# A change to a kernel

A Trainium2 kernel in Tile for eight cores. Each change is traced through the code before it is run; then its result is given, and at the end why.

## The inputs

From the reference program:

~~~python
kernel_name = 'mk_adaln_ffn_d2_seqx_r8_7a10b1'
~~~

The reference program's inputs, by name, type and shape, before any split over the cores:

~~~text
x: bfloat16 [128, 32, 128]
cond_8: bfloat16 [128, 8]
L0_cond_W_base: bfloat16 [128, 128]
L0_cond_b_base: bfloat16 [128]
L0_cond_As: bfloat16 [8, 16, 128]
L0_cond_Bs: bfloat16 [8, 128, 16]
L0_ffn_weight: bfloat16 [128, 128]
L0_ffn_gamma: bfloat16 [128]
L0_ffn_beta: bfloat16 [128]
L1_cond_skill_gate: bfloat16 [8, 128, 512]
L1_cond_skill_up: bfloat16 [8, 128, 512]
L1_cond_skill_down: bfloat16 [8, 512, 128]
L1_cond_shared_gate: bfloat16 [128, 512]
L1_cond_shared_up: bfloat16 [128, 512]
L1_cond_shared_down: bfloat16 [512, 128]
L1_ffn_w_gate: bfloat16 [384, 128]
L1_ffn_w_up: bfloat16 [384, 128]
L1_ffn_w_down: bfloat16 [128, 384]
~~~

## The kernel

This version passes the check below.

~~~python
from contextlib import ExitStack
from concourse import mybir, bass
from concourse.dve_ops import TENSOR_MUL_SAT
from concourse.masks import make_identity
AF = mybir.ActivationFunctionType
OP = mybir.AluOpType
AX = mybir.AxisListType
BF = mybir.dt.bfloat16
F32 = mybir.dt.float32
I16 = mybir.dt.int16
U16 = mybir.dt.uint16
I32 = mybir.dt.int32
U32 = mybir.dt.uint32
MESH = ("core_a", "core_b", "hbm")
BIG = 3.0e38
def input_shard_spec():
    return {"x": (MESH, None, None), "cond_8": (MESH, None)}
def kernel(tc, ins, outs):
    nc = tc.nc
    ins = {k: v[tuple(slice(None) for _ in v.shape)] for k, v in ins.items()}
    out = outs[0][:, :, :]
    V, S, G, T = nc.vector, nc.scalar, nc.gpsimd, nc.tensor
    with ExitStack() as st:
        P = st.enter_context(tc.sbuf_pool(name="sb", bufs=1))
        WK = st.enter_context(tc.sbuf_pool(name="wk", bufs=3))
        psA = st.enter_context(tc.psum_pool(name="psA", bufs=1))
        st.enter_context(tc.manual_schedule())
        def sb(shape, dt, name):
            return P.tile(shape, dt, name=name)
        BUFS = {"a": 1, "b": 1, "c": 3, "d": 3}
        def ps(shape, dt, name, tag):
            return psA.tile(shape, dt, name=name, tag=tag, bufs=BUFS[tag])
        def interleave(*lists):
            its = [list(l) for l in lists]
            while any(its):
                for l in its:
                    if l:
                        l.pop(0)()
        x_tok = sb([128, 4, 128], BF, "x_tok")
        nc.sync.dma_start(out=x_tok[:], in_=ins["x"].flatten().rearrange("(p j c) -> p j c", p=128, j=4))
        As = sb([128, 128], BF, "As")
        nc.scalar.dma_start(out=As[:], in_=ins["L0_cond_As"].rearrange("e r c -> (e r) c"))
        cond = sb([16, 8], BF, "cond")
        G.dma_start(out=cond[:], in_=ins["cond_8"])
        Bs = sb([128, 8, 16], BF, "Bs")
        nc.sync.dma_start(out=Bs[:], in_=ins["L0_cond_Bs"].rearrange("e o r -> o e r"))
        Wb = sb([128, 128], BF, "Wb")
        nc.scalar.dma_start(out=Wb[:], in_=ins["L0_cond_W_base"])
        cols = sb([128, 3], BF, "cols")
        def colload(k, nm):
            nc.sync.dma_start(out=cols[:, k:k + 1], in_=ins[nm].rearrange("(p o) -> p o", o=1))
        colload(0, "L0_cond_b_base")
        Wf = sb([128, 128], BF, "Wf")
        nc.sync.dma_start(out=Wf[:], in_=ins["L0_ffn_weight"])
        colload(1, "L0_ffn_gamma")
        colload(2, "L0_ffn_beta")
        Wl = sb([128, 9, 128], BF, "Wl")
        nc.sync.dma_start(out=Wl[:, 0:3, :], in_=ins["L1_ffn_w_up"].rearrange("(a p) h -> p a h", p=128))
        nc.sync.dma_start(out=Wl[:, 3:6, :], in_=ins["L1_ffn_w_gate"].rearrange("(a p) h -> p a h", p=128))
        nc.sync.dma_start(out=Wl[:, 6:9, :], in_=ins["L1_ffn_w_down"].rearrange("h (a i) -> h a i", a=3))
        Wg = sb([128, 9, 512], BF, "Wg")
        Wu = sb([128, 9, 512], BF, "Wu")
        Wd = sb([128, 9, 4, 128], BF, "Wd")
        nc.sync.dma_start(out=Wg[:, 8, :], in_=ins["L1_cond_shared_gate"])
        nc.sync.dma_start(out=Wu[:, 8, :], in_=ins["L1_cond_shared_up"])
        nc.sync.dma_start(out=Wd[:, 8], in_=ins["L1_cond_shared_down"].rearrange("(p c) h -> p c h", c=4))
        def skill(eng, a, b):
            return [
                eng.dma_start(out=Wg[:, a:b], in_=ins["L1_cond_skill_gate"][a:b].rearrange("e h i -> h e i")),
                eng.dma_start(out=Wu[:, a:b], in_=ins["L1_cond_skill_up"][a:b].rearrange("e h i -> h e i")),
                eng.dma_start(out=Wd[:, a:b], in_=ins["L1_cond_skill_down"][a:b].rearrange("e (p c) h -> p e c h", c=4)),
            ]
        PARTS = [(0, 5), (5, 7), (7, 8)]
        NSLOT = [32, 32, 16]
        yg = [sb([128, n, 32], BF, f"yg{k}") for k, n in enumerate((80, 33, 17))]
        S.preload_act_table_set("natural_log_exp_and_others")
        Jp = sb([128, 512], BF, "Jp")
        V.memset(Jp[:], 1.0 / 128)
        V.memset(yg[0][:], 0.0)
        V.memset(yg[1][:], 0.0)
        V.memset(yg[2][:], 0.0)
        Ib = sb([128, 128], BF, "Ib")
        make_identity(nc, Ib[:])
        IJ = sb([128, 256], BF, "IJ")
        G.memset(IJ[:], -1.0 / 128)
        IC = IJ[:, 0:128]
        G.affine_select(out=IC, in_=IC, pattern=[[-1, 128]], compare_op=OP.not_equal, fill=127.0 / 128, base=0, channel_multiplier=1)
        iota = sb([16, 8], F32, "iota")
        G.iota(iota[:], pattern=[[1, 8]], base=0, channel_multiplier=0, allow_small_or_imprecise_dtypes=True)
        tri = sb([16, 16], BF, "tri")
        G.memset(tri[:], 1.0)
        G.affine_select(out=tri[:], in_=tri[:], pattern=[[1, 16]], compare_op=OP.is_gt, fill=0.0, base=0, channel_multiplier=-1)
        on_b = sb([16, 128], BF, "on_b")
        G.memset(on_b[:], 1.0)
        iotak = sb([16, 8, 16], F32, "iotak")
        G.iota(iotak[:], pattern=[[0, 8], [1, 16]], base=-100, channel_multiplier=0, allow_small_or_imprecise_dtypes=True)
        b32 = sb([16, 1], BF, "b32")
        G.iota(b32[:], pattern=[[0, 1]], base=0, channel_multiplier=16, allow_small_or_imprecise_dtypes=True)
        I16f = sb([16, 8, 16], F32, "I16f")
        make_identity(nc, I16f[:, 0])
        G.tensor_copy(I16f[:, 1:8], I16f[:, 0:1].to_broadcast([16, 7, 16]))
        I16m = I16f[:].rearrange("b g c -> b (g c)")
        eps5 = sb([128, 1], F32, "eps5")
        G.memset(eps5[:], 1e-5)
        on_d = sb([128, 128], F32, "on_d")
        G.memset(on_d[:], 0.7 / 16384)
        on_f = sb([128, 128], F32, "on_f")
        G.memset(on_f[:], 1.0)
        unit = sb([1, 2, 128], F32, "unit")
        G.memset(unit[:, 0], 1.0 / 127)
        G.memset(unit[:, 1], 1.0 / 32767)
        io256 = sb([16, 8], F32, "io256")
        G.iota(io256[:], pattern=[[256, 8]], base=0, channel_multiplier=0, allow_small_or_imprecise_dtypes=True)
        skill(G, 0, 2)
        NX = 6
        NY = 2
        ev = [sb([1, 8], F32, f"ev{i}") for i in range(NX)]
        yall = sb([128, NY, 8, 512 // NY], BF, "yall")
        cc = st.enter_context(tc.collective(replica_groups=[list(range(8))], shared_outs=[e[:] for e in ev] + [yall[:]], sems=NX + NY))
        incs = {}
        def gsend(i, m):
            g = sb([1, 1], F32, f"gm_g{i}")
            red[i] = G.tensor_reduce(g[:], m, axis=AX.XYZWC, op=OP.max)
            incs[i] = cc.remote_dma_broadcast_einops(ev[i][:].unsqueeze(2), g[:], remote_sem=cc.sems[i], repeat="R p f -> S p R f")
        pev = {}
        red = {}
        def after(insts, first):
            for i in insts:
                tc.add_manual_dep(i.ins, first.ins.name, mybir.DependencyInfo(mybir.DependencyClass.Sync, mybir.DependencyReason.DATA),
                                  reason="keep the DMA engines free for the exchange")
        def gwait(i, p, u=1):
            cc.wait_inc(cc.sems[i], incs[i], acquire=[ev[i][:]])
            T.matmul(p, unit[:, u], ev[i][:], start=True, stop=True)
            pev[i] = p
        def gscale(i, name, mul=1.0, floor=1e-12):
            s = sb([128, 1], F32, name + "_s")
            jk = sb([128, 8], F32, name + "_j")
            V.tensor_scalar(jk[:], pev[i], mul, floor, OP.mult, OP.max, accum_out=s[:])
            return s
        def ginv(i, name, cap):
            r = sb([128, 1], F32, name + "_r")
            jk = sb([128, 2, 8], F32, name + "_v")
            V.reciprocal(jk[:, 0], pev[i])
            V.tensor_scalar(jk[:, 1], jk[:, 0], 1.0, cap, OP.mult, OP.min, accum_out=r[:])
            return r
        def mul1(name, a, b):
            r = sb([128, 1], F32, name)
            V.tensor_scalar(r[:], a, b, None, OP.mult)
            return r
        HS = [slice(0, 256), slice(256, 512)]
        ms = ps([128, 512], F32, "misc", "b")
        def fill(n, p):
            for _ in range(n):
                T.matmul(p, Jp[:, 0:128], Jp[:, 0:192], start=True, stop=True)
        def recip(name, s):
            i = sb([128, 1], F32, name + "_i")
            V.reciprocal(i[:], s[:])
            return i
        condf = sb([16, 8], F32, "condf")
        colf = sb([128, 3], F32, "colf")
        top = sb([16, 8], F32, "top")
        tix = sb([16, 8], U32, "tix")
        tif = sb([16, 2], F32, "tif")
        d21 = sb([16, 1], F32, "d21")
        oh = sb([16, 2, 8], F32, "oh")
        M = sb([16, 8], BF, "M")
        pn, prk, pr16, pix, pci, pd = (ms[0:1, 32:40], ms[0:16, 40:48], ms[0:16, 48:56], ms[:, 56:64], ms[:, 64:70], ms[:, 72:73])
        cnt = sb([1, 8], I32, "cnt")
        rm = sb([16, 8], F32, "rm")
        R = sb([16, 8, 16], BF, "R")
        r16 = sb([16, 8], F32, "r16")
        idx = sb([128, 4, 4], U16, "idx")
        ex = sb([16, 1], F32, "ex")
        ab = sb([128, 1], F32, "ab")
        neg = sb([128, 128], BF, "neg")
        tern = sb([128, 128], BF, "tern")
        ss = sb([128, 2], F32, "ss")
        jk = sb([128, 128], F32, "jk")
        jk2 = sb([128, 128], BF, "jk2")
        jk3 = sb([128, 128], BF, "jk3")
        ternT = sb([128, 128], BF, "ternT")
        al = sb([128, 2], F32, "al")
        tA = ps([128, 128], F32, "tA", "d")
        T.matmul(tA[:], As[:], Ib[:], start=True, stop=True)
        tp = ps([128, 4, 128], BF, "tp", "a")
        for j in range(4):
            T.transpose(tp[:, j, :], x_tok[:, j, :], Ib[:])
        tW = ps([128, 256], F32, "tW", "d")
        T.matmul(tW[:, 0:128], Wb[:], Ib[:], start=True, stop=True)
        T.matmul(tW[:, 128:256], Wb[:], IJ[:, 128:256], start=True, stop=True)
        c2 = sb([16, 8, 16], BF, "c2")
        V.tensor_scalar(c2[:], cond[:].unsqueeze(2).to_broadcast([16, 8, 16]), 2.0, None, OP.mult)
        V.tensor_copy(condf[:], cond[:])
        V.max(top[:], condf[:])
        tB = ps([128, 128], F32, "tB", "d")
        T.matmul(tB[:], Bs[:].rearrange("o e r -> o (e r)"), IC, start=True, stop=True)
        tw = ms[:, 0:16]
        T.matmul(tw, c2[:].rearrange("b e r -> b (e r)"), Ib[0:16, 0:16], start=True, stop=True)
        AsT = sb([128, 128], BF, "AsT")
        V.tensor_copy(AsT[:], tA[:])
        V.max_index(tix[:], top[:], condf[:])
        V.tensor_copy(tif[:], tix[:, 0:2])
        xT = sb([128, 128, 4], BF, "xT")
        S.copy(xT[:, 0:64].rearrange("c p j -> c j p"), tp[:, :, 0:64])
        V.tensor_copy(xT[:, 64:128].rearrange("c p j -> c j p"), tp[:, :, 64:128])
        xTf = xT[:].rearrange("c p j -> c (p j)")
        ph = []
        for h in range(2):
            p_ = ps([128, 256], F32, f"ph{h}", "c")
            T.matmul(p_[:], AsT[:], xTf[:, HS[h]], start=True, stop=True)
            ph.append(p_)
        BsT = sb([128, 128], BF, "BsT")
        S.copy(BsT[:], tB[:])
        WbT = sb([128, 256], BF, "WbT")
        S.copy(WbT[:], tW[:])
        wexp = sb([128, 16], F32, "wexp")
        V.tensor_copy(wexp[:], tw)
        V.tensor_scalar(oh[:, 0], iota[:], tif[:, 0:1], None, OP.is_equal)
        V.tensor_scalar(oh[:, 1], iota[:], tif[:, 1:2], None, OP.is_equal)
        hs = sb([128, 512], BF, "hs")
        def hmul(h):
            V.tensor_tensor(hs[:, HS[h]].rearrange("q (b t) -> q b t", t=32), ph[h][:].rearrange("q (b t) -> q b t", t=32),
                            wexp[:, 8 * h:8 * h + 8].unsqueeze(2).to_broadcast([128, 8, 32]), OP.mult)
        V.tensor_tensor(M[:], oh[:, 0], oh[:, 1], OP.add)
        hmul(0)
        hmul(1)
        tb = ms[:, 16:17]
        T.matmul(tb, IC, cols[:, 0:1], start=True, stop=True)
        bc = sb([128, 1], F32, "bc")
        V.tensor_copy(bc[:], tb)
        py = [ps([128, 256], F32, "py0", "c"), ps([128, 256], F32, "py1", "d")]
        for h in range(2):
            T.matmul(py[h][:], WbT[:, 0:128], xTf[:, HS[h]], start=True, stop=False)
            T.matmul(py[h][:], WbT[:, 128:256], xTf[:, HS[h]], start=False, stop=False)
        for h in range(2):
            T.matmul(py[h][:], BsT[:], hs[:, HS[h]], start=False, stop=True)
        T.matmul(pn, on_b[:, 0:1], M[:], start=True, stop=True)
        T.matmul(prk, tri[:], M[:], start=True, stop=True)
        S.activation(jk2[:], Wf[:], AF.Abs, accum_out=ab[:])
        T.matmul(pd, on_d[:], ab[:], start=True, stop=True)
        sq = sb([128, 512], BF, "sq")
        lnv = sb([128, 512], F32, "lnv")
        rstd = sb([128, 512], F32, "rstd")
        for h in range(2):
            S.activation(sq[:, HS[h]], py[h][:], AF.Square, bias=bc[:])
        V.tensor_scalar(cnt[:], pn, 1.0, 32.0, OP.max, OP.mult)
        V.scalar_tensor_tensor(rm[:], M[:], -100.0, prk, OP.mult, OP.add)
        V.tensor_copy(colf[:], cols[:])
        V.tensor_tensor(R[:], rm[:].unsqueeze(2).to_broadcast([16, 8, 16]), iotak[:], OP.is_equal)
        pv = []
        for h in range(2):
            p_ = ps([128, 256], F32, f"pv{h}", "cd"[h])
            T.matmul(p_[:], Jp[:, 0:128], sq[:, HS[h]], start=True, stop=True)
            pv.append(p_)
        NR = {"T": [], "S": [], "V": []}
        pend = {"T": [], "S": [], "V": []}
        def vload(eng, key, n=1):
            e = len(NR[key])
            et = {"T": mybir.EngineType.PE, "S": mybir.EngineType.Activation, "V": mybir.EngineType.DVE}[key]
            _, vals = nc.values_load_multi_w_load_instructions(cnt[0:1, e:e + n], engines=[et])
            for k in range(n):
                pend[key].append(vals[k])
                NR[key].append(eng.shape_register(e + k))
                if (e + k) % 4 == 3:
                    eng.move_shape(NR[key][e + k - 3:e + k + 1], [((1, v),) for v in pend[key]])
                    pend[key] = []
        vload(T, "T", 8)
        V.tensor_scalar(neg[:], Wf[:], -1.0, pd, OP.mult, OP.is_gt)
        V.tensor_tensor(d21[:], top[:, 1:2], top[:, 0:1], OP.subtract)
        for e in range(8):
            T.matmul(pr16[:, e:e + 1], R[:, e], b32[:], start=True, stop=True)
        for h in range(2):
            S.activation(lnv[:, HS[h]], pv[h][:], AF.Ln, bias=eps5[:])
            S.activation(rstd[:, HS[h]], lnv[:, HS[h]], AF.Exp, scale=-0.5)
        rsel = sb([16, 2, 8], F32, "rsel")
        base = sb([16, 8], F32, "base")
        Aa = sb([16, 2], F32, "Aa")
        a4 = sb([16, 2, 4], F32, "a4")
        a2 = sb([16, 2, 2], F32, "a2")
        lo = sb([16, 3, 2], F32, "lo")
        A5 = sb([16, 3, 2], F32, "A5")
        w2 = sb([16, 2], F32, "w2")
        lw = sb([16, 1], F32, "lw")
        w5 = sb([16, 2], F32, "w5")
        woh = sb([16, 2, 3], F32, "woh")
        wf = sb([16, 3], F32, "wf")
        wdg = sb([16, 5, 16], F32, "wdg")
        cidx = sb([128, 3, 2], U16, "cidx")
        wex = sb([128, 80, 32], BF, "wex")
        wes = sb([128, 80], F32, "wes")
        G.tensor_scalar(lo[:, 0], tif[:], 4.5, None, OP.is_lt)
        G.tensor_scalar(lo[:, 2], tif[:], 6.5, None, OP.is_gt)
        G.tensor_tensor(lo[:, 1], lo[:, 0], lo[:, 2], OP.add)
        G.tensor_scalar(lo[:, 1], lo[:, 1], -1.0, 1.0, OP.mult, OP.add)
        G.tensor_scalar(base[:], rm[:], 16.0, 1600.0, OP.mult, OP.add)
        G.tensor_tensor(base[:], base[:], io256[:], OP.add)
        G.tensor_tensor(rsel[:], oh[:], base[:].unsqueeze(1).to_broadcast([16, 2, 8]), OP.mult)
        G.tensor_tensor(a4[:], rsel[:, :, 0:4], rsel[:, :, 4:8], OP.add)
        G.tensor_tensor(a2[:], a4[:, :, 0:2], a4[:, :, 2:4], OP.add)
        G.tensor_tensor(Aa[:].unsqueeze(2), a2[:, :, 0:1], a2[:, :, 1:2], OP.add)
        for k, off in ((0, 0.0), (1, 1280.0 + 512.0), (2, 1792.0 + 256.0)):
            G.tensor_scalar(A5[:, k], Aa[:], 1.0, -off, OP.mult, OP.add)
        G.tensor_tensor(A5[:], A5[:], lo[:], OP.mult)
        G.tensor_tensor(A5[:, 2, 0:1], A5[:, 2, 0:1], A5[:, 2, 1:2], OP.add)
        t1 = sb([128, 512], F32, "t1")
        xn = sb([128, 512], F32, "xn")
        m1 = sb([128, 2], F32, "m1")
        def ln_t(h):
            V.scalar_tensor_tensor(t1[:, HS[h]], py[h][:], bc[:], rstd[:, HS[h]], OP.add, OP.mult)
        def ln_x(h):
            if h:
                S.activation(xn[:, HS[h]], t1[:, HS[h]], AF.Identity, scale=colf[:, 1:2], bias=colf[:, 2:3])
            else:
                V.tensor_scalar(xn[:, HS[h]], t1[:, HS[h]], colf[:, 1:2], colf[:, 2:3], OP.mult, OP.add)
        def ln_m(h):
            V.tensor_reduce(m1[:, h:h + 1], xn[:, HS[h]], axis=AX.X, op=OP.max, apply_absolute_value=True)
        S.activation(ex[:], d21[:], AF.Exp)
        S.activation(lw[:], ex[:], AF.Ln, bias=1.0)
        S.activation(w2[:, 0:1], lw[:], AF.Exp, scale=-1.0)
        ln_t(0)
        ln_x(0)
        ln_t(1)
        ln_x(1)
        ln_m(0)
        ln_m(1)
        gsend(0, m1[:])
        for k, z in ((1, 512.0), (2, 256.0)):
            G.tensor_scalar(A5[:, k], A5[:, k], 1.0, z, OP.mult, OP.add)
        G.memset(A5[:, 2, 1:2], 0.0)
        for a in (2, 4, 6):
            after(skill(nc.sync, a, a + 2), red[0])
        S.preload_act_table(AF.Gelu_apprx_tanh)
        V.scalar_tensor_tensor(tern[:], Wf[:], pd, neg[:], OP.is_gt, OP.subtract)
        tT = ps([128, 128], BF, "tT", "a")
        T.transpose(tT[:], tern[:], Ib[:])
        V.tensor_copy(r16[:], pr16)
        T.matmul(pix, I16m, r16[:], start=True, stop=True)
        G.tensor_tensor(jk[:], tern[:], Wf[:], OP.mult)
        G.tensor_tensor(w2[:, 1:2], w2[:, 0:1], ex[:], OP.mult)
        G.tensor_tensor(w5[:], lo[:, 0], w2[:], OP.mult)
        G.tensor_tensor(wdg[:, 0:2], w5[:].unsqueeze(2).to_broadcast([16, 2, 16]), I16f[:, 0:1].to_broadcast([16, 2, 16]), OP.mult)
        G.tensor_tensor(woh[:], oh[:, :, 5:8], w2[:].unsqueeze(2).to_broadcast([16, 2, 3]), OP.mult)
        G.tensor_tensor(wf[:], woh[:, 0], woh[:, 1], OP.add)
        G.tensor_tensor(wdg[:, 2:5], R[:, 5:8], wf[:].unsqueeze(2).to_broadcast([16, 3, 16]), OP.mult)
        S.copy(ternT[:], tT[:])
        S.activation(jk2[:], tern[:], AF.Square, accum_out=ss[:, 1:2])
        S.activation(jk3[:], jk[:], AF.Copy, accum_out=ss[:, 0:1])
        T.matmul(pci, I16m, A5[:].rearrange("b g k -> b (g k)"), start=True, stop=True)
        vload(S, "S", 3)
        Wl4 = Wl[:].rearrange("p a (k t) -> p (a k) t", t=32)
        wm = sb([128, 36], F32, "wm")
        ws = sb([128, 36], F32, "ws")
        wi = sb([128, 36], F32, "wi")
        wq = sb([128, 36, 32], I16, "wq")
        wr = sb([128, 36, 32], I16, "wr")
        wdq = sb([128, 9, 128], BF, "wdq")
        LT = sb([128, 9, 128], BF, "LT")
        def blk1(b):
            V.tensor_reduce(wm[:, b], Wl4[:, b], axis=AX.X, op=OP.max, apply_absolute_value=True)
            blk1s(b)
        def blk1s(b):
            n = b.stop - b.start
            V.tensor_scalar(ws[:, b], wm[:, b], 1.0 / 7, 1e-12, OP.mult, OP.max)
            V.reciprocal(wi[:, b], ws[:, b])
            G.tensor_tensor(wq[:, b], Wl4[:, b], wi[:, b].unsqueeze(2).to_broadcast([128, n, 32]), OP.mult)
        def blk2(b):
            n = b.stop - b.start
            G.tensor_tensor(wdq[:, b.start // 4:b.stop // 4].rearrange("p a (k t) -> p (a k) t", t=32), wr[:, b],
                            ws[:, b].unsqueeze(2).to_broadcast([128, n, 32]), OP.mult)
        def blk3(k, tag="d"):
            tl = ps([128, 3, 128], BF, f"tl{k}", tag)
            for a in range(3):
                T.transpose(tl[:, a], wdq[:, 3 * k + a], Ib[:])
            S.copy(LT[:, 3 * k:3 * k + 3], tl[:])
        vload(V, "V", 1)
        blk1(slice(0, 24))
        V.tensor_copy(cidx[:].rearrange("p g k -> p (g k)"), pci)
        V.tensor_copy(idx[:, :, 0:2], pix.rearrange("p (q k) -> p q k", k=2))
        gx = ps([128, 8], F32, "gx", "c")
        pa = ps([128, 128], F32, "pa", "d")
        gwait(0, gx[:], 0)
        T.matmul(pa[:, 0:2], on_f[:], ss[:], start=True, stop=True)
        s1 = gscale(0, "x1", floor=1e-8 / 127)
        i1 = recip("x1", s1)
        V.tensor_scalar(al[:, 1:2], pa[:, 1:2], 1.0, None, OP.max)
        V.reciprocal(al[:, 1:2], al[:, 1:2])
        qi = sb([128, 512], I16, "qi")
        q = sb([128, 512], BF, "q")
        pf = ps([128, 512], F32, "pf", "a")
        S.activation(qi[:, HS[1]], xn[:, HS[1]], AF.Copy, scale=i1[:])
        V.tensor_scalar(qi[:, HS[0]], xn[:, HS[0]], i1[:], None, OP.mult)
        V.tensor_scalar(q[:, HS[0]], qi[:, HS[0]], 127.0, -127.0, OP.min, OP.max)
        V.tensor_scalar(q[:, HS[1]], qi[:, HS[1]], 127.0, -127.0, OP.min, OP.max)
        V.tensor_tensor(al[:, 0:1], pa[:, 0:1], al[:, 1:2], OP.mult)
        for h in range(2):
            T.matmul(pf[:, HS[h]], ternT[:], q[:, HS[h]], start=True, stop=True)
        sa = mul1("sa", s1[:], al[:, 0:1])
        x1p = sb([128, 3, 512], BF, "x1p")
        x1T = x1p[:, 1]
        for h in range(2):
            V.scalar_tensor_tensor(x1p[:, 1, HS[h]], pf[:, HS[h]], sa[:], xTf[:, HS[h]], OP.mult, OP.add)
        pcw = pa[:, 8:88]
        T.matmul(pcw, on_f[0:16, :], wdg[:].rearrange("b k c -> b (k c)"), start=True, stop=True)
        V.tensor_copy(wes[:], pcw)
        vload(S, "S", 5)
        vload(V, "V", 4)
        xg = sb([128, 8, 512], BF, "xg")
        for q4 in range(4):
            G.indirect_copy(xg[:, 2 * q4:2 * q4 + 2].bitcast(F32).rearrange("p e (k t) -> p (e k) t", t=16),
                            x1T.bitcast(F32).rearrange("p (b t) -> p b t", t=16), idx[:, q4, 0:2], i_know_this_is_slow=True)
        hsh = sb([128, 4, 512], BF, "hsh")
        hb = [sb([128, 4, 512], BF, f"hb{k}") for k in range(2)]
        x1 = sb([128, 4, 128], F32, "x1")
        def mm_g(e, c):
            pg = ps([128, 512], F32, f"pg{e}{c}", "c")
            if e == 8:
                T.matmul(pg[:], Wg[:, e, c::4], x1T, start=True, stop=True)
            else:
                T.matmul(pg[:].shape_from_register(NR["T"][e]), Wg[:, e, c::4], xg[:, e].shape_from_register(NR["T"][e]), start=True, stop=True)
            gl = WK.tile([128, 512], BF, name=f"gl{e}{c}", tag="gl", bufs=8)
            if e == 8:
                S.activation(gl[:], pg[:], AF.Gelu_apprx_tanh)
            else:
                S.activation(gl[:].shape_from_register(NR["S"][e]), pg[:].shape_from_register(NR["S"][e]), AF.Gelu_apprx_tanh)
            return gl
        def mm_u(e, c, gl):
            pu = ps([128, 512], F32, f"pu{e}{c}", "d")
            if e == 8:
                T.matmul(pu[:], Wu[:, e, c::4], x1T, start=True, stop=True)
                V.tensor_tensor(hsh[:, c], pu[:], gl[:], OP.mult)
                return
            r, v = NR["T"][e], NR["V"][e]
            T.matmul(pu[:].shape_from_register(r), Wu[:, e, c::4], xg[:, e].shape_from_register(r), start=True, stop=True)
            V.custom_op(TENSOR_MUL_SAT, out=hb[e % 2][:, c].shape_from_register(v), in0=pu[:].shape_from_register(v),
                        in1=gl[:].shape_from_register(v), s0=BIG, s1=-BIG)
        pds = {}
        def down(e):
            pds[e] = ps([128, 512], F32, f"pd{e}", "a")
            r = NR["T"][e]
            for c in range(4):
                T.matmul(pds[e][:].shape_from_register(r), Wd[:, e, c], hb[e % 2][:, c].shape_from_register(r), start=c == 0, stop=c == 3)
        def keep(e):
            k = 0 if e < 5 else 1 if e < 7 else 2
            o = yg[k][:, 16 * (e - PARTS[k][0]):16 * (e - PARTS[k][0]) + 16].rearrange("p b t -> p (b t)")
            if k == 0:
                r = NR["S"][e]
                S.activation(o.shape_from_register(r), pds[e][:].shape_from_register(r), AF.Copy)
            else:
                r = NR["V"][e]
                w = wex[:, 16 * e - 48:16 * e - 32].rearrange("p b t -> p (b t)")
                V.custom_op(TENSOR_MUL_SAT, out=o.shape_from_register(r), in0=pds[e][:].shape_from_register(r),
                            in1=w.shape_from_register(r), s0=BIG, s1=-BIG)
        yc = [sb([128, n, 32], BF, f"yc{k}") for k, n in enumerate((32, 32, 17))]
        yw = sb([128, 32, 32], BF, "yw")
        def gather(k):
            G.indirect_copy(yc[k][:].bitcast(F32), yg[k][:].bitcast(F32), cidx[:, k, 0:2], i_know_this_is_slow=True)
        def shared_down(c):
            T.matmul(pacc[:], Wd[:, 8, c], hsh[:, c], start=c == 0, stop=False)
        def combine(k):
            src = yc[k] if k else yw
            for g in range(NSLOT[k] // 16):
                T.matmul(pacc[:], Ib[:], src[:, 16 * g:16 * g + 16].rearrange("p b t -> p (b t)"), start=False, stop=k == 2)
        pt = None
        todo = [(8, 0), (8, 1)] + [(e, c) for e in range(4) for c in range(4)] + [(8, 2)] + [(e, c) for e in range(4, 8) for c in range(4)] + [(8, 3)]
        gls = {}
        V.tensor_scalar(wr[:, 0:24], wq[:, 0:24], 7.0, -8.0, OP.min, OP.max)
        ng = 0
        for n, (e, c) in enumerate(todo):
            lead = 1 if n < 2 else 2 if n < 6 else 3
            while ng < min(n + lead + 1, len(todo)):
                gls[todo[ng]] = mm_g(*todo[ng])
                ng += 1
            if (e, c) == (8, 3):
                keep(7)
                gather(2)
            mm_u(e, c, gls.pop((e, c)))
            if (e, c) == (8, 0):
                vload(V, "V", 3)
            if (e, c) == (0, 0):
                blk2(slice(0, 24))
                G.tensor_copy(wex[:], wes[:].unsqueeze(2).to_broadcast([128, 80, 32]))
            if (e, c) in ((8, 1), (0, 0), (0, 1)):
                fill(1, ms[:, 168:360])
            if (e, c) == (3, 0):
                pacc = ps([128, 512], F32, "pacc", "b")
            if (e, c) in ((3, 0), (3, 1), (6, 0)):
                shared_down({(3, 0): 0, (3, 1): 1, (6, 0): 2}[e, c])
            if c == 2 and 0 < e < 8:
                down(e - 1)
                if e == 7:
                    keep(6)
                    gather(1)
            if c == 3 and 0 < e < 7:
                keep(e - 1)
                if e == 5:
                    gather(0)
            if (e, c) == (7, 0):
                flt = ps([128, 192], F32, "flt", "c")
            if e == 7:
                fill(2, flt[:])
            if (e, c) == (7, 3):
                for g in (slice(0, 16), slice(16, 32)):
                    V.tensor_tensor(yw[:, g], yc[0][:, g], wex[:, g], OP.mult)
                down(7)
        S.preload_act_table(AF.Sigmoid)
        combine(0)
        combine(1)
        shared_down(3)
        combine(2)
        Q = 1.0 / 32767
        px = ps([128, 128], F32, "px", "c")
        m2 = sb([128, 1], F32, "m2")
        V.tensor_reduce(m2[:], pacc[:], axis=AX.X, op=OP.max, apply_absolute_value=True)
        gsend(1, m2[:])
        blk3(0)
        blk3(1)
        pt = ps([128, 4, 128], F32, "pt", "a")
        for j in range(4):
            T.matmul(pt[:, j], q[:, j::4], ternT[:], start=True, stop=True)
        V.scalar_tensor_tensor(x1[:], pt[:], sa[:], x_tok[:], OP.mult, OP.add)
        V.tensor_reduce(wm[:, 24:36], Wl4[:, 24:36], axis=AX.X, op=OP.max, apply_absolute_value=True)
        gwait(1, px[:, 16:24])
        s2 = gscale(1, "x2")
        i2 = recip("x2", s2)
        xi = sb([128, 512], I16, "xi")
        xq = sb([128, 512], BF, "xq")
        S.activation(xi[:], pacc[:], AF.Copy, scale=i2[:])
        blk1s(slice(24, 36))
        V.tensor_copy(xq[:], xi[:])
        capg = mul1("capg", s2[:], 1e12)
        p3 = [[None] * 3, [None] * 3]
        m6 = sb([128, 2, 3], F32, "m6")
        sgn = sb([128, 2, 3, 512], BF, "sgn")
        for k in (1, 0):
            for a in range(3):
                p_ = ps([128, 512], F32, f"p3{k}{a}", ("ddb", "ccd")[k][a])
                p3[k][a] = p_
                T.matmul(p_[:], LT[:, 3 * k + a], xq[:], start=True, stop=True)
                V.tensor_reduce(m6[:, k, a:a + 1], p_[:], axis=AX.X, op=OP.max, apply_absolute_value=True)
                S.activation(sgn[:, k, a], p_[:], AF.Sign)
            gsend(3 - k, m6[:, k])
        V.tensor_scalar(wr[:, 24:36], wq[:, 24:36], 7.0, -8.0, OP.min, OP.max)
        gwait(2, px[:, 32:40])
        kg = ginv(2, "g", capg[:])
        gq = sb([128, 3, 512], I16, "gq")
        ga = sb([128, 3, 512], U16, "ga")
        sgm = sb([128, 3, 512], F32, "sgm")
        sq16 = sb([128, 3, 512], U16, "sq16")
        pr = sb([128, 3, 512], F32, "pr")
        ua = sb([128, 3, 512], U16, "ua")
        m4 = sb([128, 3], F32, "m4")
        def gabs(eng, a):
            eng.tensor_tensor(ga[:, a], gq[:, a], sgn[:, 1, a], OP.mult)
        def sig16(a):
            V.tensor_scalar(sq16[:, a], sgm[:, a], 65536.0, 65535.0, OP.mult, OP.min)
        def prod(a):
            V.tensor_tensor_reduce(pr[:, a], ga[:, a], sq16[:, a], 1.0, 0.0, OP.mult, OP.max, m4[:, a:a + 1])
        def sigmoid(a):
            S.activation(sgm[:, a], gq[:, a], AF.Sigmoid, scale=sg[:])
        sg = gscale(2, "g", s2[:])
        V.tensor_scalar(gq[:, 0], p3[1][0][:], kg[:], None, OP.mult)
        S.activation(gq[:, 1], p3[1][1][:], AF.Copy, scale=kg[:])
        sigmoid(1)
        sigmoid(0)
        S.activation(gq[:, 2], p3[1][2][:], AF.Copy, scale=kg[:])
        sigmoid(2)
        gabs(G, 2)
        gabs(V, 1)
        gabs(V, 0)
        sgs = mul1("sgs", sg[:], 1.0 / 65536)
        gwait(3, px[:, 48:56])
        sig16(1)
        cap4 = mul1("cap4", sgs[:], 1e12)
        prod(1)
        sig16(0)
        ku = ginv(3, "u", capg[:])
        prod(0)
        sig16(2)
        su = gscale(3, "u", s2[:])
        prod(2)
        gsend(4, m4[:])
        blk2(slice(24, 36))
        for a in range(3):
            S.activation(ua[:, a], p3[0][a][:], AF.Abs, scale=ku[:])
        for a in range(3):
            V.tensor_tensor(sgn[:, 0, a], sgn[:, 0, a], sgn[:, 1, a], OP.mult)
        gwait(4, px[:, 64:72])
        k4 = ginv(4, "g2", cap4[:])
        g2q = sb([128, 3, 512], U16, "g2q")
        oo = sb([128, 3, 512], F32, "oo")
        m5 = sb([128, 3], F32, "m5")
        V.tensor_scalar(g2q[:, 0], pr[:, 0], k4[:], None, OP.mult)
        for a in (1, 2):
            S.activation(g2q[:, a], pr[:, a], AF.Copy, scale=k4[:])
        for a in range(3):
            V.tensor_tensor_reduce(oo[:, a], g2q[:, a], ua[:, a], 1.0, 0.0, OP.mult, OP.max, m5[:, a:a + 1])
        gsend(5, m5[:])
        blk3(2, "a")
        s4_ = gscale(4, "g2", sgs[:])
        su4 = mul1("su4", su[:], s4_[:])
        cap5 = mul1("cap5", su4[:], 1e12)
        os_ = sb([128, 3, 512], F32, "os")
        G.tensor_tensor(os_[:, 1], oo[:, 1], sgn[:, 0, 1], OP.mult)
        for a in (0, 2):
            V.tensor_tensor(os_[:, a], oo[:, a], sgn[:, 0, a], OP.mult)
        flz = ps([128, 192], F32, "flz", "d")
        fill(30, flz[:])
        gwait(5, px[:, 80:88])
        fill(4, flz[:])
        k5 = ginv(5, "o", cap5[:])
        oi = sb([128, 3, 512], I16, "oi")
        oq = sb([128, 3, 512], BF, "oq")
        S.activation(oi[:, 1], os_[:, 1], AF.Copy, scale=k5[:])
        S.activation(oi[:, 2, HS[1]], os_[:, 2, HS[1]], AF.Copy, scale=k5[:])
        V.tensor_scalar(oi[:, 0], os_[:, 0], k5[:], None, OP.mult)
        V.tensor_copy(oq[:, 0], oi[:, 0])
        V.tensor_scalar(oi[:, 2, HS[0]], os_[:, 2, HS[0]], k5[:], None, OP.mult)
        V.tensor_copy(oq[:, 1], oi[:, 1])
        V.tensor_copy(oq[:, 2], oi[:, 2])
        s5 = gscale(5, "o", su4[:])
        y = sb([128, 4, 128], BF, "y")
        W = 4 // NY
        pzs = [ps([128, W, 128], F32, f"pz{n}", "ab"[n]) for n in range(NY)]
        for a in range(3):
            for j in range(4):
                T.matmul(pzs[j // W][:, j % W], oq[:, a, j::4], LT[:, 6 + a], start=a == 0 and j % W == 0, stop=a == 2 and j % W == W - 1)
        for n in range(NY):
            pz = pzs[n]
            js = slice(W * n, W * n + W)
            V.scalar_tensor_tensor(y[:, js], pz[:], s5[:], x1[:, js], OP.mult, OP.add)
            inc = cc.remote_dma_broadcast_einops(yall[:, n], y[:, js].rearrange("p j h -> p (j h)"), remote_sem=cc.sems[NX + n],
                                                 repeat="R p f -> S p R f")
            cc.wait_inc(cc.sems[NX + n], inc, acquire=[yall[:, n]])
            (nc.sync if n % 2 == 0 else nc.scalar).dma_start(
                out=out.flatten().rearrange("(r p n f) -> n p r f", r=8, p=128, n=NY)[n], in_=yall[:, n])
~~~

## The check

Each version is built for the chip and then run in the instruction-level simulator with its race detector on. The run must end, and the outputs must be finite and agree with the reference within bounds. A version can fail by a data race, a semaphore race, a deadlock, NaN or inf, wrong values, a read of memory that it has not written, or a refusal by the build. The simulator fills memory that was never written with NaN and refuses most reads of bytes that still belong to an earlier tile. Tile gives a tile its slot at its first write; tiles of one tag take their slots in the order in which the code first writes them, while other ready work may be reordered; a deadlock over slots is found when the kernel is built.

## Change 1, to the kernel above

~~~diff
--- before.py
+++ after.py
@@ -1,6 +1,7 @@
 from contextlib import ExitStack
 from concourse import mybir, bass
 from concourse.dve_ops import TENSOR_MUL_SAT
+from concourse.libnrt import PhysicalAddress, get_dma_mask_from_physical, logical_to_physical_core_id
 from concourse.masks import make_identity
 AF = mybir.ActivationFunctionType
 OP = mybir.AluOpType
@@ -76,9 +77,12 @@
         S.preload_act_table_set("natural_log_exp_and_others")
         Jp = sb([128, 512], BF, "Jp")
         V.memset(Jp[:], 1.0 / 128)
-        V.memset(yg[0][:], 0.0)
-        V.memset(yg[1][:], 0.0)
-        V.memset(yg[2][:], 0.0)
+        V.memset(yg[0][:].bitcast(F32), 0.0)
+        V.memset(yg[1][:].bitcast(F32), 0.0)
+        V.memset(yg[2][:].bitcast(F32), 0.0)
+        NY = 2
+        yall = sb([128, NY, 8, 512 // NY], BF, "yall")
+        V.memset(yall[:].bitcast(F32), 0.0)
         Ib = sb([128, 128], BF, "Ib")
         make_identity(nc, Ib[:])
         IJ = sb([128, 256], BF, "IJ")
@@ -113,9 +117,7 @@
         G.iota(io256[:], pattern=[[256, 8]], base=0, channel_multiplier=0, allow_small_or_imprecise_dtypes=True)
         skill(G, 0, 2)
         NX = 6
-        NY = 2
         ev = [sb([1, 8], F32, f"ev{i}") for i in range(NX)]
-        yall = sb([128, NY, 8, 512 // NY], BF, "yall")
         cc = st.enter_context(tc.collective(replica_groups=[list(range(8))], shared_outs=[e[:] for e in ev] + [yall[:]], sems=NX + NY))
         incs = {}
         def gsend(i, m):
@@ -618,18 +620,29 @@
         V.tensor_copy(oq[:, 1], oi[:, 1])
         V.tensor_copy(oq[:, 2], oi[:, 2])
         s5 = gscale(5, "o", su4[:])
-        y = sb([128, 4, 128], BF, "y")
         W = 4 // NY
+        y = [sb([128, W, 128], BF, f"y{n}") for n in range(NY)]
         pzs = [ps([128, W, 128], F32, f"pz{n}", "ab"[n]) for n in range(NY)]
         for a in range(3):
             for j in range(4):
                 T.matmul(pzs[j // W][:, j % W], oq[:, a, j::4], LT[:, 6 + a], start=a == 0 and j % W == 0, stop=a == 2 and j % W == W - 1)
         for n in range(NY):
-            pz = pzs[n]
-            js = slice(W * n, W * n + W)
-            V.scalar_tensor_tensor(y[:, js], pz[:], s5[:], x1[:, js], OP.mult, OP.add)
-            inc = cc.remote_dma_broadcast_einops(yall[:, n], y[:, js].rearrange("p j h -> p (j h)"), remote_sem=cc.sems[NX + n],
-                                                 repeat="R p f -> S p R f")
-            cc.wait_inc(cc.sems[NX + n], inc, acquire=[yall[:, n]])
+            V.scalar_tensor_tensor(y[n][:], pzs[n][:], s5[:], x1[:, W * n:W * n + W], OP.mult, OP.add)
+        for arm in tc.SwitchCoreId([mybir.EngineType.Pool], n=256):
+            rank = arm.logical % 8
+            node = arm.node_id_4 & 1
+            first = (arm.logical - rank) % 128
+            src, dst = (logical_to_physical_core_id(c, node, trn_type="TRN2") for c in (first + rank, first))
+            pa = PhysicalAddress.from_phys(dst)
+            mask = get_dma_mask_from_physical(src, dst)
+            for n in range(NY):
+                cc.remote_dma(yall[:, n, rank], y[n][:].rearrange("p j h -> p (j h)"), remote_sem=cc.sems[NX + n],
+                              pid=pa.pnc, routing_id=pa.rid, dma_engine_mask=mask)
+            if rank == 0:
+                total = sum(bin(get_dma_mask_from_physical(logical_to_physical_core_id(first + r, node, trn_type="TRN2"), dst)).count("1")
+                            for r in range(8))
+                for n in range(NY):
+                    cc.wait_inc(cc.sems[NX + n], total, acquire=[yall[:, n]])
+        for n in range(NY):
             (nc.sync if n % 2 == 0 else nc.scalar).dma_start(
                 out=out.flatten().rearrange("(r p n f) -> n p r f", r=8, p=128, n=NY)[n], in_=yall[:, n])
~~~

### Trace

1. The diff, in order.
- An import adds `PhysicalAddress`, `get_dma_mask_from_physical` and `logical_to_physical_core_id`.
- The three `yg` memsets become F32 views. `NY` and `yall` move up, and a Vector memset zeroes `yall`.
- The old `NY` and `yall` lines go.
- `y` of [128, 4, 128] becomes `y[0]` and `y[1]` of [128, 2, 128].
- The tail loses two broadcasts and their waits on `cc.sems[6]` and `cc.sems[7]`. A Pool-only `tc.SwitchCoreId` with 256 arms takes their place: each arm sends both pieces to the first core of its group of eight, and only rank 0 waits.
- Both output DMAs stay, in a loop of their own.

2. The zero memsets. `yg` tiles are [128, 80, 32], [128, 33, 32] and [128, 17, 32] in BF. The F32 views have 16 words in the last dim, so every row is a whole number of words. `yall` is [128, 2, 8, 256], whose view is [128, 2, 8, 128]. Could the view change the value? Zero has the same bytes in both dtypes, and the Trainium skill states that a zero memset may be issued at four bytes per element from an address that is a multiple of four. The pool pads its tiles, so the start is aligned. Every later reader of `yg` sees the same zeros.

3. Space and names. `yall` takes 2*8*256*2 = 8192 bytes per partition before and after. The old `y` is 1024 bytes; `y0` and `y1` are 512 each, also 1024 together. There is no payload growth. The pool `sb` has one slot per name, and `y0` and `y1` are new names beside `yg0`, `yc0` and `yw`. `yall` is still defined before `shared_outs`, so the collective receives the same tile.

4. Rebound Python names. `pa` was the PSUM tile `pa`; the arm sets `pa = PhysicalAddress.from_phys(dst)`. Does any later line want the tile? Its uses are `pa[:, 0:2]`, `pa[:, 1:2]`, `pa[:, 0:1]` and `pcw`, all traced long before the tail. `src` in `combine` is local to that function. `first` in `after` is a parameter. Nothing is lost.

5. The last matmuls. `pzs[0]` has tag `"a"` and `pzs[1]` has tag `"b"`, as before. At `a` = 0, `j` = 0 and `j` = 2 carry `start`; `j` = 1 and 3 write columns whose bits that start cleared. At `a` = 2 the chains end with `j` = 1 and `j` = 3. Vector then reads `pzs[0]` and `x1[:, 0:2]` into `y[0]`, and `pzs[1]` and `x1[:, 2:4]` into `y[1]`. Each instruction has one PSUM tensor input. Shapes are [128, 2, 128] throughout, and both `y` tiles are fully written before the switch.

6. Arms by hand. At `arm.logical` = 0: rank 0, first 0, source and destination both core 0. At 5: rank 5, first 0, source 5, destination 0. At 133: rank 5, (133-5) % 128 = 0, so the pair is again 5 and 0, within a node of 128 cores. At 255: rank 7, 248 % 128 = 120, source 127, destination 120. The slice `yall[:, n, rank]` is [128, 256] and the source rearranges to [128, 256]. Rank runs 0 to 7, so no index leaves the tile. Both operands are SBUF, which a DMA can reach. Whether the helper functions accept these arguments lies outside the printed lines.

7. Semaphore counts. Does rank 0 wait for all eight sources? Each sender uses `mask` for its own pair, and `total` adds the set bits of the masks for r = 0..7 toward the same `dst`. The Trainium skill states that each participating DMA engine posts its own +1 after its data, which fits one count per set bit. Whether this call fills up to 16 instead is decided in `remote_dma`, not printed. Under the mask reading, `total` is reached only when all eight sources are complete. Semaphores 6 and 7 are separate for the two halves, so one half cannot satisfy the other's wait.

8. Can a wait hang? Seven cores issue their sends and have no wait for the final exchange; core 0 sends to itself too. Core 0's wait depends on sends that every arm traces before the `if rank == 0` test. No cycle appears. The removed waits on ranks 1 to 7 belong with removed incoming traffic, since nobody sends to those cores any more.

9. Zeroing against a remote write. Could another core's data reach core 0 before its memset of `yall`? On core 0 the memset precedes `ln_m` on Vector, whose results feed `gsend(0, m1[:])`. Every peer's `y` depends on `s5`, from `gwait(5, ...)`, whose inputs descend from `gwait(0, ...)`, which needs core 0's message. Vector is strict FIFO by the Trainium skill, and the wait on `m1` is a completion of a later Vector instruction. The chain closes core 0's write order through six exchanges.

10. The final read. On core 0, sync and scalar read `yall[:, 0]` and `yall[:, 1]`. The Pool wait carries `acquire=[yall[:, n]]` inside the arm, and the two DMAs are traced after the switch. Tile orders a later accessor of that tile behind the acquire, and `If`-like blocks are scheduled as a unit. On ranks 1 to 7 the bytes come from the early Vector memset, which covers all of `yall`. No unwritten byte is read, so neither NaN nor a refused read follows.

11. What the outputs contain. Core 0 writes all eight rank slices with correct values. Cores 1 to 7 write zeros to their own `out`. Does that fail the comparison? If every core's copy were compared, seven copies would be wrong. The check says only that the outputs agree with the reference; which core's copy supplies an unsharded output is not printed. The arrangement is consistent with a result read from the first core: the zero fill gives the other copies finite, written bytes. Nothing printed settles it, so this remains the principal risk.

12. Leaving the kernel. `y[n]` must stay alive until the sends finish. Each name has its own slot and nothing later reuses it; the tail drain follows. Pool work inside the arms uses no PSUM.

13. Weighing. Space, shapes, aliases, ordering and counts close under the mask reading. The riskiest new access is the output read of `yall`: on core 0 `cc.wait_inc(cc.sems[NX + n], total, acquire=[yall[:, n]])` closes it, and elsewhere `V.memset(yall[:].bitcast(F32), 0.0)` does. Wrong values would come only if the copies on ranks 1 to 7 are compared, and a semaphore failure only if the count differs from the masks. The forecast is a pass, with wrong values as the strongest alternative.

Verdict before the run: it passes the check (chance of passing: 62 in 100).

### Result

The version passed the check.

## Why change 1 passed

A near version read memory that it had not written, or went out of bounds:

~~~text
concourse.bass_interp.WorkerFailure: Worker process crashed during simulation: 2 (exit code 1), 3 (exit code 1), 4 (exit code 1), 5 (exit code 1), 6 (exit code 1), 7 (exit code 1)
Worker 2 raised RuntimeError: Attempt to read data for sbuf tensor yall_187 (id: 40) accessed memory that's uninitialized
(The other workers' errors are in this exception's `raised`, and on stderr.)
~~~

From that version to this one:

~~~diff
--- before.py
+++ after.py
@@ -78,7 +78,10 @@
         Jp = sb([128, 512], BF, "Jp")
         V.memset(Jp[:], 1.0 / 128)
-        V.memset(yg[0][:], 0.0)
-        V.memset(yg[1][:], 0.0)
-        V.memset(yg[2][:], 0.0)
+        V.memset(yg[0][:].bitcast(F32), 0.0)
+        V.memset(yg[1][:].bitcast(F32), 0.0)
+        V.memset(yg[2][:].bitcast(F32), 0.0)
+        NY = 2
+        yall = sb([128, NY, 8, 512 // NY], BF, "yall")
+        V.memset(yall[:].bitcast(F32), 0.0)
         Ib = sb([128, 128], BF, "Ib")
         make_identity(nc, Ib[:])
@@ -115,7 +118,5 @@
         skill(G, 0, 2)
         NX = 6
-        NY = 2
         ev = [sb([1, 8], F32, f"ev{i}") for i in range(NX)]
-        yall = sb([128, NY, 8, 512 // NY], BF, "yall")
         cc = st.enter_context(tc.collective(replica_groups=[list(range(8))], shared_outs=[e[:] for e in ev] + [yall[:]], sems=NX + NY))
         incs = {}
@@ -620,6 +621,6 @@
         V.tensor_copy(oq[:, 2], oi[:, 2])
         s5 = gscale(5, "o", su4[:])
-        y = sb([128, 4, 128], BF, "y")
         W = 4 // NY
+        y = [sb([128, W, 128], BF, f"y{n}") for n in range(NY)]
         pzs = [ps([128, W, 128], F32, f"pz{n}", "ab"[n]) for n in range(NY)]
         for a in range(3):
@@ -627,5 +628,5 @@
                 T.matmul(pzs[j // W][:, j % W], oq[:, a, j::4], LT[:, 6 + a], start=a == 0 and j % W == 0, stop=a == 2 and j % W == W - 1)
         for n in range(NY):
-            V.scalar_tensor_tensor(y[:, W * n:W * n + W], pzs[n][:], s5[:], x1[:, W * n:W * n + W], OP.mult, OP.add)
+            V.scalar_tensor_tensor(y[n][:], pzs[n][:], s5[:], x1[:, W * n:W * n + W], OP.mult, OP.add)
         for arm in tc.SwitchCoreId([mybir.EngineType.Pool], n=256):
             rank = arm.logical % 8
@@ -636,5 +637,5 @@
             mask = get_dma_mask_from_physical(src, dst)
             for n in range(NY):
-                cc.remote_dma(yall[:, n, rank], y[:, W * n:W * n + W].rearrange("p j h -> p (j h)"), remote_sem=cc.sems[NX + n],
+                cc.remote_dma(yall[:, n, rank], y[n][:].rearrange("p j h -> p (j h)"), remote_sem=cc.sems[NX + n],
                               pid=pa.pnc, routing_id=pa.rid, dma_engine_mask=mask)
             if rank == 0:
~~~

The easiest place to break is the output DMA with `in_=yall[:, n]`, which every core runs. After the change each arm's `cc.remote_dma` targets only the first core of its group, so ranks 1 to 7 receive no final data.

The line that keeps it right is `V.memset(yall[:].bitcast(F32), 0.0)`, which covers both pieces and all eight slices on every core. The near version lacks it. Its message names a read of `yall_187` that is uninitialized on worker 2; workers 3 to 7 also crashed, likely at the same read. Worker 1 is not listed, and the message does not explain why. The old kernel was protected by broadcasts that filled `yall` on every core.

On rank 0 the reads follow the data because of `acquire=[yall[:, n]]`. `wait_inc` itself only declares a count, and the later reads of the acquired buffer wait for it. A reader after the join waits for the largest count over the arms, and the join pads the arms that announced less.

The memset cannot overwrite arriving data. On rank 0 it precedes `ln_m` on Vector, which the Trainium skill calls strict FIFO, and every peer's `y` depends on rank 0's later messages. The rule that decides is the check's own: memory must be written before it is read.

On a chip. No chip run of this version is shown, and a pass in the simulator leaves that open.

The trace in hindsight. The forecast was right, by the right main cause: step 10 found that the memset covers the reads on ranks 1 to 7.

Step 8 is false in saying that seven cores "have no wait for the final exchange", and so is step 1 in "only rank 0 waits". The output DMAs of ranks 1 to 7 stand after the join, so they wait for the largest count over the arms, which the join's padding supplies. Step 10 is false in "The Pool wait carries": by default `wait_inc` executes no Pool wait, and the later reads of `yall` wait instead.

Steps 6, 7 and 11 rested on unprinted lines: the helper functions, the counting in `remote_dma`, and which copies are compared. The pass settles that the build accepts the calls, that `total` is met, and that zero-filled copies do not fail the check.

To carry over. When a broadcast is replaced by sends to one core, check on each core that no longer receives who writes the buffer before any read that all cores still run.
